# A change to a kernel

A Trainium2 kernel in Tile for eight cores. Each change is traced through the code before it is run; then its result is given, and at the end why.

## The inputs

From the reference program:

~~~python
kernel_name = 'mk_prb_d1_jaxref_r4_e54384'
_drawn_inputs = setup_float32
def setup_float32(seed: int=0):
    np.random.seed(seed)
    _w = jnp.asarray
    def _L0_attn_setup():
        import jax, jax.numpy as jnp
        import numpy as np
        NUM_HEADS = 16
        ROPE_BASE = 10000.0
        def _rotate_half(x):
            xr = x.reshape(*x.shape[:-1], -1, 2)
            x1, x2 = (xr[..., 0], xr[..., 1])
            return jnp.stack((-x2, x1), axis=-1).reshape(x.shape)
        def _rope(x):
            hd = x.shape[-1]
            n = x.shape[-2]
            inv_freq = 1.0 / ROPE_BASE ** (jnp.arange(0, hd, 2, dtype=jnp.float32) / hd)
            freqs = jnp.outer(jnp.arange(n, dtype=jnp.float32), inv_freq)
            freqs = jnp.repeat(freqs, 2, axis=-1)
            return x * jnp.cos(freqs) + _rotate_half(x) * jnp.sin(freqs)
        key = jax.random.key(0)
        k0, k1, k2 = jax.random.split(key, 3)
        B, N, D = (2, 512, 256)
        X = jax.random.normal(k0, (B, N, D), jnp.float32)
        Wqkv = jax.random.normal(k1, (D, 3 * D), jnp.float32) * D ** (-0.5)
        Wout = jax.random.normal(k2, (D, D), jnp.float32) * D ** (-0.5)
        bout = jnp.zeros((D,), jnp.float32)
        return {'X': X, 'Wqkv': Wqkv, 'Wout': Wout, 'bout': bout}
    _L0_attn_in = _L0_attn_setup()
    def _L0_ffn_setup():
        import jax, jax.numpy as jnp
        import numpy as np
        NUM_TRUE = 8
        NUM_NULL = 2
        NUM_EXPERTS = NUM_TRUE + NUM_NULL
        TOP_K = 2
        key = jax.random.key(0)
        k0, k1, k2 = jax.random.split(key, 3)
        B, S, D = (4, 512, 256)
        inputs = jax.random.normal(k0, (B, S, D), dtype=jnp.float32)
        gate_w = jax.random.normal(k1, (NUM_EXPERTS, D), dtype=jnp.float32) * 0.02
        gate_b = jnp.zeros((NUM_EXPERTS,), dtype=jnp.float32)
        expert_w = jax.random.normal(k2, (NUM_TRUE, D, D), dtype=jnp.float32) * 0.02
        expert_b = jnp.zeros((NUM_TRUE, D), dtype=jnp.float32)
        return {'inputs': inputs, 'gate_w': gate_w, 'gate_b': gate_b, 'expert_w': expert_w, 'expert_b': expert_b}
    _L0_ffn_in = _L0_ffn_setup()
    _d = {'L0_attn_X': _L0_attn_in['X'], 'L0_attn_Wqkv': _L0_attn_in['Wqkv'], 'L0_attn_Wout': _L0_attn_in['Wout'], 'L0_attn_bout': _L0_attn_in['bout'], 'L0_ffn_gate_w': _L0_ffn_in['gate_w'], 'L0_ffn_gate_b': _L0_ffn_in['gate_b'], 'L0_ffn_expert_w': _L0_ffn_in['expert_w'], 'L0_ffn_expert_b': _L0_ffn_in['expert_b']}
    _x0 = _d['L0_attn_X']
    _d['L0_attn_X'] = jax.random.normal(jax.random.fold_in(jax.random.key(0), 1), (2, 2048, 256), dtype=_x0.dtype)
    del _x0
    return _d
def setup_float32(seed=0):
    import zlib
    import numpy as np
    out = dict(_drawn_inputs(seed))
    spreads = {'L0_attn_bout': (0.0, 0.1), 'L0_ffn_gate_b': (0.0, 0.1), 'L0_ffn_expert_b': (0.0, 0.1)}
    factors = {}
    for name, (base, spread) in spreads.items():
        noise = np.random.default_rng([zlib.crc32(name.encode()), seed]).standard_normal(out[name].shape)
        drawn = base * np.exp(spread * noise) if base else spread * noise
        out[name] = jnp.asarray(drawn.astype(out[name].dtype))
    for name, factor in factors.items():
        out[name] = (out[name] * factor).astype(out[name].dtype)
    return out
def setup_inputs():
    return {k: jnp.asarray(v).astype(jnp.bfloat16) for k, v in setup_float32(0).items()}
~~~

## The kernel

This version passes the check below.

~~~python
import contextlib
import numpy as np
import ml_dtypes
import concourse.bass as bass
import concourse.tile as tile
from concourse import mybir
F32 = mybir.dt.float32
BF16 = mybir.dt.bfloat16
ALU = mybir.AluOpType
ACTF = mybir.ActivationFunctionType
AX = mybir.AxisListType
N = 2048
D = 256
GROUPS = [list(range(8))]
PIECES = [(0, 512), (512, 512), (1024, 512), (1536, 384), (1920, 128)]
SUBS = [(0, 0, 256), (0, 256, 256), (1, 512, 512), (2, 1024, 512), (3, 1536, 384), (4, 1920, 128)]
def input_shard_spec():
    return {"L0_attn_X": ("core_a", None, None)}
def _tables():
    inv = 1.0 / 10000.0 ** (np.arange(0, 16, 2, dtype=np.float32) / 16)
    fr = np.outer(np.arange(N, dtype=np.float32), inv)
    fr = np.repeat(fr, 2, axis=-1)
    half = np.concatenate([np.cos(fr), np.sin(fr)], axis=1).T
    rope = np.tile(half, (4, 1)).astype(ml_dtypes.bfloat16)
    i = np.arange(128)
    ident = np.eye(128, dtype=np.float32)
    tri = (i[None, :] >= i[:, None]).astype(np.float32)
    fold = ((i[:, None] // 32 == i[None, :] // 32) & (i[:, None] % 16 == i[None, :] % 16)).astype(np.float32)
    ones = np.ones((128, 128), np.float32)
    sel = ((i[:, None] % 32 == 16) & (i[:, None] // 32 == np.arange(4)[None, :])).astype(np.float32)
    consts = np.concatenate([ident, fold, tri, ones, sel], axis=1).astype(ml_dtypes.bfloat16)
    return rope, consts
def _plan():
    lanes = []
    for h in range(4):
        lane = [[]]
        full = room = 384
        for si, (pi, q0, qw) in enumerate(SUBS):
            for kb in range((q0 + qw) // 128):
                a = max(q0, 128 * kb)
                while a < q0 + qw:
                    w = min(room, q0 + qw - a)
                    lane[-1].append((pi, h, kb, a, w, full - room))
                    a += w
                    room -= w
                    if room == 0:
                        lane.append([])
                        room = full
            if si < 2:
                full = room = (448, 512)[si]
        if not lane[-1]:
            lane.pop()
        lanes.append(lane)
    banks = [lanes[h][r] for r in range(len(lanes[0])) for h in range(4)]
    width = [b[-1][5] + b[-1][4] for b in banks]
    groups, i, odd = [], 0, 0
    while i < len(banks):
        n = 1
        while n < 3 - odd and i + n < len(banks) and width[i + n] == width[i]:
            n += 1
        groups.append((banks[i:i + n], width[i]))
        i += n
        odd ^= 1
    return groups
def kernel(tc: tile.TileContext, ins: dict, outs: list) -> None:
    nc = tc.nc
    ET = mybir.EngineType
    x_d = ins["L0_attn_X"]
    wqkv_d = ins["L0_attn_Wqkv"]
    wout_d = ins["L0_attn_Wout"]
    bout_d = ins["L0_attn_bout"]
    gw_d = ins["L0_ffn_gate_w"]
    gb_d = ins["L0_ffn_gate_b"]
    ew_d = ins["L0_ffn_expert_w"]
    eb_d = ins["L0_ffn_expert_b"]
    out_d = outs[0]
    rope_np, const_np = _tables()
    rope_dd = nc.inline_tensor(rope_np, name="rope_tab")
    const_dd = nc.inline_tensor(const_np, name="const_tab")
    scratch = nc.dram_tensor("c_scratch", [8, 512], BF16)
    st = contextlib.ExitStack()
    with st:
        const = st.enter_context(tc.tile_pool(name="const", bufs=1))
        work = st.enter_context(tc.tile_pool(name="work", bufs=2))
        ppool = st.enter_context(tc.tile_pool(name="ppool", bufs=5))
        ps_s = st.enter_context(tc.psum_pool(name="ps_s", bufs=1))
        ps_o = st.enter_context(tc.psum_pool(name="ps_o", bufs=1))
        ps_m = st.enter_context(tc.psum_pool(name="ps_m", bufs=2))
        st.enter_context(tc.manual_schedule())
        X = const.tile([128, 16, 256], BF16, name="X")
        xv = x_d[0, :, :].rearrange("(n p) d -> p n d", p=128)
        cst = const.tile([128, 516], BF16, name="cst")
        rope = const.tile([128, N], BF16, name="rope")
        wfull = const.tile([128, 2, 3, 4, 64], BF16, name="wfull")
        warm = const.tile([128, 1], F32, name="warm")
        wsrc = const.tile([128, 512], BF16, name="wsrc")
        VA = const.tile([128, 16, 4, 32], BF16, name="VA")
        woutp = const.tile([128, 4, 256], BF16, name="woutp")
        xo = const.tile([128, 4, 256], BF16, name="xo")
        gw = const.tile([10, 256], BF16, name="gw")
        gb = const.tile([128, 10], BF16, name="gb")
        ebias = const.tile([9, 256], BF16, name="ebias")
        ew = const.tile([128, 8, 2, 256], BF16, name="ew")
        nc.vector.memset(wsrc[:], 0.0)
        nc.vector.memset(warm[:], 0.0)
        nc.sync.dma_start(out=X[:, 0:2, :], in_=xv[:, 0:2, :])
        nc.scalar.dma_start(out=cst[:, 0:256], in_=const_dd[:, 0:256])
        nc.sync.dma_start(out=X[:, 2:4, :], in_=xv[:, 2:4, :])
        nc.scalar.dma_start(out=wfull[:].rearrange("p k s g c -> p k (s g c)"), in_=wqkv_d[:, :].rearrange("(k p) n -> p k n", p=128))
        nc.sync.dma_start(out=rope[:, 0:512], in_=rope_dd[:, 0:512])
        nc.sync.dma_start(out=X[:, 4:8, :], in_=xv[:, 4:8, :])
        nc.scalar.activation(out=warm[:], in_=warm[:], func=ACTF.Exp)
        ga = nc.scalar.partition_id() % 4
        nc.sync.dma_start(out=cst[:, 256:516], in_=const_dd[:, 256:516])
        nc.sync.dma_start(out=rope[:, 512:1024], in_=rope_dd[:, 512:1024])
        nc.gpsimd.memset(VA[:], 1.0)
        gpool = nc.gpsimd.partition_id() % 4
        nc.vector.memset(woutp[:], 0.0)
        bdve = nc.vector.partition_id() // 4
        osend = [const.tile([128, 2, 512], BF16, name="osend%d" % c) for c in range(3)]
        for c in range(3):
            nc.vector.memset(osend[c][:], 0.0)
        gs = nc.sync.partition_id() % 4
        nc.sync.dma_start(out=xo[:], in_=x_d[0, :, :].rearrange("(c g p) d -> p c g d", g=4, p=128)[:, :, bass.ds(gs, 1), :].squeeze(2))
        nc.sync.dma_start(out=X[:, 8:12, :], in_=xv[:, 8:12, :])
        nc.sync.dma_start(out=gw[:], in_=gw_d[:, :])
        nc.sync.dma_start(out=gb[:], in_=gb_d[:].partition_broadcast(128))
        nc.sync.dma_start(out=rope[:, 1024:2048], in_=rope_dd[:, 1024:2048])
        nc.sync.dma_start(out=X[:, 12:16, :], in_=xv[:, 12:16, :])
        nc.sync.dma_start(out=ebias[0:8, :], in_=eb_d[:, :])
        nc.sync.dma_start(out=ebias[8:9, :], in_=bout_d[:].rearrange("(o d) -> o d", o=1))
        nc.sync.dma_start(out=ew[:], in_=ew_d[:, :, :].rearrange("e (k p) n -> p e k n", p=128))
        wo_v = wout_d[:, :].rearrange("(g h i) n -> h i g n", g=4, h=4)
        for h in range(4):
            nc.sync.dma_start(out=woutp[32 * h:32 * h + 16, :, :], in_=wo_v[h])
        ident = cst[:, 0:128]
        fold = cst[:, 128:256]
        tri = cst[:, 256:384]
        ones = cst[:, 384:512]
        sel = cst[:, 512:516]
        wps = ps_o.tile([128, 512], F32, name="OT")
        def dummy(n):
            for _ in range(n):
                nc.tensor.matmul(wps[:], lhsT=wsrc[:, 0:128], rhs=wsrc[:], start=True, stop=True)
        dummy(14)
        wqk = const.tile([128, 2, 8, 2, 8, 2], BF16, name="wqk")
        wv = const.tile([128, 2, 64], BF16, name="wv")
        def wslice(s, g):
            return wfull[:, :, s, bass.ds(g, 1), :].squeeze(2)
        def wprep_act(s, g):
            r = wslice(s, g)
            nc.scalar.copy(out=wqk[:, :, 4 * s:4 * s + 4, 0].rearrange("p k h i t -> p k h (i t)"), in_=r.rearrange("p k (h i) -> p k h i", h=4))
            rt = r.rearrange("p k (h i t) -> p k h i t", h=4, t=2)
            nc.scalar.mul(out=wqk[:, :, 4 * s:4 * s + 4, 1, :, 0], in_=rt[:, :, :, :, 1], mul=-1.0)
            nc.scalar.copy(out=wqk[:, :, 4 * s:4 * s + 4, 1, :, 1], in_=rt[:, :, :, :, 0])
        wqk_f = wqk[:].rearrange("p k a b c d -> p k (a b c d)")
        XT = const.tile([128, 2, N], BF16, name="XT")
        QK = const.tile([128, 2, N], BF16, name="QK")
        KT = const.tile([128, N], BF16, name="KT")
        QT = QK[:, 0, :]
        stats = const.tile([128, 16, 6], F32, name="stats")
        mv = const.tile([128, 16, 2], F32, name="mv")
        rstd = const.tile([128, 16], F32, name="rstd")
        nmr = const.tile([128, 16], F32, name="nmr")
        ve = const.tile([128, 16], F32, name="ve")
        mhalf = const.tile([128, 4], F32, name="mhalf")
        nc.vector.memset(mhalf[:], -0.5)
        def rows(i):
            return X[:, i, :]
        def ln_stats(i0, n):
            for i in range(i0, i0 + n):
                nc.vector.bn_stats(out=stats[:, i, :], in_=rows(i))
            for i in range(i0, i0 + n):
                nc.vector.bn_aggr(out=mv[:, i, :], in_=stats[:, i, :])
        def ln_rstd(i0, n):
            nc.vector.tensor_scalar(out=ve[:, i0:i0 + n], in0=mv[:, i0:i0 + n, 1], scalar1=1e-5, scalar2=None, op0=ALU.add)
            nc.gpsimd.tensor_tensor(out=rstd[:, i0:i0 + n], in0=ve[:, i0:i0 + n], in1=mhalf[:, 0:n], op=ALU.pow)
        def ln_dve(i, dst):
            nc.vector.tensor_scalar(out=dst, in0=rows(i), scalar1=mv[:, i, 0:1], scalar2=rstd[:, i:i + 1], op0=ALU.subtract, op1=ALU.mult)
        def ln_pool(i0, n, dst):
            nc.gpsimd.tensor_tensor(out=nmr[:, i0:i0 + n], in0=mv[:, i0:i0 + n, 0], in1=rstd[:, i0:i0 + n], op=ALU.mult)
            nc.gpsimd.tensor_scalar(out=nmr[:, i0:i0 + n], in0=nmr[:, i0:i0 + n], scalar1=-1.0, scalar2=None, op0=ALU.mult)
            for i in range(i0, i0 + n):
                nc.gpsimd.tensor_scalar(out=dst[:, i - i0, :], in0=rows(i), scalar1=rstd[:, i:i + 1], scalar2=nmr[:, i:i + 1], op0=ALU.mult, op1=ALU.add)
        def transposes(src, n):
            tp = ps_m.tile([128, 2, 128 * n], BF16, name="misc")
            for j in range(n):
                for k in range(2):
                    nc.tensor.transpose(tp[:, k, 128 * j:128 * j + 128], src[:, j, 128 * k:128 * k + 128], ident)
            return tp
        def proj(dst, s, t0, tw):
            for k in range(2):
                nc.tensor.matmul(dst, lhsT=wqk_f[:, k, 128 * s:128 * s + 128], rhs=XT[:, k, t0:t0 + tw], start=(k == 0), stop=(k == 1))
        def vproj(n0, n):
            vp = ps_m.tile([128, n, 64], F32, name="misc")
            for j in range(n):
                for k in range(2):
                    nc.tensor.matmul(vp[:, j, :], lhsT=XT[:, k, 128 * (n0 + j):128 * (n0 + j) + 128], rhs=wv[:, k, :], start=(k == 0), stop=(k == 1))
            return vp
        def vcopy(vp, n0, n):
            nc.vector.tensor_copy(out=VA[:, n0:n0 + n, :, 0:16], in_=vp[:].rearrange("p j (h i) -> p j h i", h=4))
        def ropemul(s, ps, t0, tw):
            nc.vector.tensor_tensor(out=QK[:, s, t0:t0 + tw], in0=ps, in1=rope[:, t0:t0 + tw], op=ALU.mult)
        stats_done = [0]
        def stats_gen(n0, xn):
            ln_stats(n0, 2)
            yield 0.95, 0, 1
            ln_stats(n0 + 2, 2)
            ln_rstd(n0, 4)
            ln_pool(n0, 4, xn)
            stats_done[0] += 1
            yield 1.0, 0, 1
        def chunk_gen(t0, xn):
            n0, tw = t0 // 128, 512
            for hf in range(2):
                tp = transposes(xn[:, 2 * hf:2 * hf + 2, :], 2)
                nc.vector.tensor_copy(out=XT[:, :, t0 + 256 * hf:t0 + 256 * hf + 256], in_=tp[:])
                yield 0.35, 0.25, 1
            pk = ps_m.tile([128, tw], F32, name="misc")
            proj(pk[:], 1, t0, tw)
            ropemul(1, pk[:], t0, tw)
            yield 0.6, 0.5, 1
            pf = ps_m.tile([128, tw], F32, name="misc")
            nc.tensor.matmul(pf[:], lhsT=fold, rhs=QK[:, 1, t0:t0 + tw], start=True, stop=True)
            nc.vector.tensor_copy(out=KT[:, t0:t0 + tw], in_=pf[:])
            yield 0.6, 0.25, 1
            pq = ps_m.tile([128, tw], F32, name="misc")
            proj(pq[:], 0, t0, tw)
            ropemul(0, pq[:], t0, tw)
            yield 0.6, 0.5, 1
            vp = vproj(n0, 4)
            vcopy(vp, n0, 4)
            yield 0.35, 0.3, 1
        every = {pi: const.tile([128, 8, PIECES[pi][1]], BF16, name="every%d" % pi) for pi in (3, 4)}
        orecv = [const.tile([128, 8, 128], BF16, name="orecv%d" % c) for c in range(3)]
        y_all = [const.tile([128, 8, 256], BF16, name="y_all%d" % c) for c in range(3)]
        f_last = const.tile([128, 8, 256], BF16, name="f_last")
        f_mine = const.tile([128, 4, 256], BF16, name="f_mine")
        turn = [0]
        def next_stream():
            turn[0] += 1
            return "s%d" % (turn[0] % 3)
        def gather(dst, src):
            with tc.collective(replica_groups=GROUPS, shared_outs=[dst], sems=1, stream=next_stream()) as cc:
                (recv,) = cc.sems
                cc.remote_dma_broadcast_einops(dst, src, remote_sem=recv, repeat="R p f -> S p R f")
                cc.wait_inc(recv, 16, acquire=[dst])
        def exchange(dst, src):
            with tc.collective(replica_groups=GROUPS, shared_outs=[dst], sems=1, stream=next_stream()) as cc:
                (recv,) = cc.sems
                cc.remote_dma_broadcast_einops(dst, src, remote_sem=recv, rearrange="R p S f -> S p R f")
                cc.wait_inc(recv, 16, acquire=[dst])
        def finish_gen(pi, osb):
            q0, qw = PIECES[pi]
            nt = qw // 128
            lt = ps_m.tile([128, nt, 4], F32, name="misc")
            for j in range(nt):
                nc.tensor.matmul(lt[:, j, :], lhsT=osb[:, 128 * j:128 * j + 128], rhs=sel, start=True, stop=True)
            rl = work.tile([128, 4, 4, 1], F32, name="rl")
            nc.vector.reciprocal(out=rl[:, 0:nt, :, 0], in_=lt[:])
            rx = work.tile([128, 4, 4, 32], BF16, name="rx")
            nc.vector.tensor_copy(out=rx[:, 0:nt], in_=rl[:, 0:nt].to_broadcast([128, nt, 4, 32]))
            yield 0.6, 0.2, 1
            rb = ps_m.tile([128, 512], F32, name="misc")
            for j in range(nt):
                nc.tensor.matmul(rb[:, 128 * j:128 * j + 128], lhsT=rx[:, j].rearrange("p h i -> p (h i)"), rhs=ident, start=True, stop=True)
            if pi < 3:
                nc.vector.tensor_tensor(out=osend[pi][:, bass.ds(bdve, 1), :].squeeze(1), in0=osb[:], in1=rb[:], op=ALU.mult)
                exchange(orecv[pi][:], osend[pi][:].rearrange("p b (g f) -> p (b g) f", g=4))
            else:
                otn = work.tile([128, 512], BF16, name="otn")
                nc.vector.tensor_tensor(out=otn[:, 0:qw], in0=osb[:, 0:qw], in1=rb[:, 0:qw], op=ALU.mult)
                gather(every[pi][:], otn[:, 0:qw])
            yield 0.6, 0.2, 1
        def own_gen(c):
            while not f_done[0]:
                yield 0, 0, 1
            w = ps_m.tile([128, 256], F32, name="misc")
            for r in range(8):
                nc.tensor.matmul(w[:], lhsT=orecv[c][:, r, :], rhs=woutp[:, r % 4, :], start=(r == 0), stop=(r == 7))
            y = work.tile([128, 256], BF16, name="y_own")
            nc.vector.tensor_tensor(out=y[:], in0=w[:], in1=f_mine[:, c, :], op=ALU.add)
            gather(y_all[c][:], y[:])
            for b in range(2):
                nc.sync.dma_start(out=out_d[b, 512 * c:512 * c + 512, :].rearrange("(g p) d -> p g d", p=128), in_=y_all[c][:, 4 * b:4 * b + 4, :])
            yield 0.35, 0.9, 1
        def out_tile(pi, j, y, w):
            q0, qw = PIECES[pi]
            jc = (q0 + 128 * j) // 128 % 4
            for b in range(2):
                for gg in range(4):
                    nc.tensor.matmul(w[:, b, :], lhsT=every[pi][:, 4 * b + gg, 128 * j:128 * j + 128], rhs=woutp[:, gg, :], start=(gg == 0), stop=(gg == 3))
            nc.vector.tensor_tensor(out=y[:, j], in0=w, in1=f_last[:, jc:jc + 5:4, :], op=ALU.add)
            nc.sync.dma_start(out=out_d[:, q0 + 128 * j:q0 + 128 * j + 128, :].rearrange("b p d -> p b d"), in_=y[:, j])
        def out_gen(pi):
            nt = PIECES[pi][1] // 128
            y = work.tile([128, nt, 2, 256], BF16, name="y%d" % nt)
            for j in range(nt):
                w = ps_m.tile([128, 2, 256], F32, name="misc")
                out_tile(pi, j, y, w[:])
                yield 0.6, 0.9, 1
        def ffn_gen():
            while stats_done[0] < 2:
                yield 0, 0, 1
            mvo = const.tile([128, 4, 2], F32, name="mvo")
            rso = const.tile([128, 4], F32, name="rso")
            nc.gpsimd.tensor_copy(out=mvo[:], in_=mv[:].rearrange("p (c g) s -> p c g s", g=4)[:, :, bass.ds(gpool, 1), :].squeeze(2))
            nc.gpsimd.tensor_copy(out=rso[:], in_=rstd[:].rearrange("p (c g) -> p c g", g=4)[:, :, bass.ds(gpool, 1)].squeeze(2))
            xnT = const.tile([128, 2, 512], BF16, name="xnT")
            xrT = const.tile([128, 2, 512], BF16, name="xrT")
            tp = transposes(xo, 4)
            nc.vector.tensor_copy(out=xrT[:], in_=tp[:])
            yield 0.6, 0.5, 1
            gp = ps_m.tile([128, 2, 10], BF16, name="misc")
            for k in range(2):
                nc.tensor.transpose(gp[:, k, :], gw[:, 128 * k:128 * k + 128], ident[0:10, 0:10])
            gwT = const.tile([128, 2, 10], BF16, name="gwT")
            nc.vector.tensor_copy(out=gwT[:], in_=gp[:])
            yield 0.1, 0.1, 1
            lp = ps_m.tile([128, 5, 10], F32, name="misc")
            for j in range(4):
                for k in range(2):
                    nc.tensor.matmul(lp[:, j, :], lhsT=xrT[:, k, 128 * j:128 * j + 128], rhs=gwT[:, k, :], start=(k == 0), stop=(k == 1))
            for k in range(2):
                nc.tensor.matmul(lp[:, 4, :], lhsT=ones, rhs=gwT[:, k, :], start=(k == 0), stop=(k == 1))
            lraw = const.tile([128, 5, 10], F32, name="lraw")
            nc.vector.tensor_copy(out=lraw[:], in_=lp[:])
            lg = const.tile([128, 4, 10], F32, name="lg")
            lm = const.tile([128, 4, 10], F32, name="lm")
            top = const.tile([128, 4, 8], F32, name="top")
            rep = const.tile([128, 4, 10], F32, name="rep")
            pool = nc.gpsimd
            pool.tensor_tensor(out=lm[:], in0=lraw[:, 4:5, :].to_broadcast([128, 4, 10]), in1=mvo[:, :, 0:1].to_broadcast([128, 4, 10]), op=ALU.mult)
            pool.tensor_tensor(out=lm[:], in0=lraw[:, 0:4, :], in1=lm[:], op=ALU.subtract)
            pool.tensor_tensor(out=lm[:], in0=lm[:], in1=rso[:].unsqueeze(2).to_broadcast([128, 4, 10]), op=ALU.mult)
            pool.tensor_tensor(out=lg[:], in0=lm[:], in1=gb[:].unsqueeze(1).to_broadcast([128, 4, 10]), op=ALU.add)
            yield 0.1, 0.2, 1
            for j in range(4):
                nc.vector.max(out=top[:, j, :], in_=lg[:, j, :])
            pe = const.tile([128, 4, 10], F32, name="pe")
            pool.tensor_tensor(out=pe[:], in0=lg[:], in1=top[:, :, 0:1].to_broadcast([128, 4, 10]), op=ALU.subtract)
            pool.memset(top[:, :, 2:8], 3.0e38)
            yield 0.4, 0, 1
            for j in range(4):
                nc.vector.match_replace(out=rep[:, j, :], in_to_replace=top[:, j, :], in_values=lg[:, j, :], imm_value=-3.0e38)
            nc.vector.tensor_tensor(out=rep[:], in0=rep[:], in1=lg[:], op=ALU.not_equal)
            nc.scalar.activation(out=pe[:], in_=pe[:], func=ACTF.Exp)
            pool.tensor_tensor(out=pe[:], in0=pe[:], in1=rep[:], op=ALU.mult)
            yield 0.5, 0, 2
            den = const.tile([128, 4, 1], F32, name="den")
            dz = const.tile([128, 4, 1], F32, name="dz")
            nc.vector.reduce_sum(out=den[:], in_=pe[:, :, 0:8], axis=AX.X)
            nc.vector.scalar_tensor_tensor(out=dz[:], in0=den[:], scalar=0.0, in1=den[:], op0=ALU.is_equal, op1=ALU.add)
            nc.vector.reciprocal(out=dz[:], in_=dz[:])
            cw = const.tile([128, 4, 8], BF16, name="cw")
            pool.tensor_tensor(out=cw[:], in0=pe[:, :, 0:8], in1=dz[:].to_broadcast([128, 4, 8]), op=ALU.mult)
            cT = const.tile([9, 512], BF16, name="cT")
            pool.memset(cT[:], 1.0)
            yield 0.5, 0, 2
            cp = ps_m.tile([8, 512], BF16, name="misc")
            for j in range(4):
                nc.tensor.transpose(cp[:, 128 * j:128 * j + 128], cw[:, j, :], ident)
            nc.vector.tensor_copy(out=cT[0:8, :], in_=cp[:])
            nc.sync.dma_start(out=scratch[:, :], in_=cT[0:8, :])
            cb = const.tile([128, 8, 512], BF16, name="cb")
            for e in range(0, 8, 4):
                nc.sync.dma_start(out=cb[:, e:e + 4], in_=scratch[e:e + 4, :].partition_broadcast(128))
            yield 0.35, 0.3, 4
            while not done_chunks[0]:
                yield 0, 0, 1
            for k in range(2):
                nc.sync.dma_start(out=xnT[:, k, :].rearrange("p (c t) -> p c t", c=4), in_=XT[:, k, :].rearrange("p (c g t) -> p c g t", c=4, g=4)[:, :, bass.ds(gs, 1), :].squeeze(2))
            yield 0, 0, 3
            xs = const.tile([128, 8, 2, 512], BF16, name="xs")
            def scale(j, e0, eng):
                t = slice(128 * j, 128 * j + 128)
                eng.tensor_tensor(out=xs[:, e0:e0 + 4, :, t], in0=xnT[:, :, t].unsqueeze(1).to_broadcast([128, 4, 2, 128]), in1=cb[:, e0:e0 + 4, t].unsqueeze(2).to_broadcast([128, 4, 2, 128]), op=ALU.mult)
            scale(2, 4, pool)
            scale(3, 4, pool)
            scale(0, 0, nc.vector)
            yield 0.6, 0, 1
            for j in range(4):
                fp = ps_m.tile([128, 256], F32, name="misc")
                nc.tensor.matmul(fp[:], lhsT=cT[:, 128 * j:128 * j + 128], rhs=ebias[:], start=True, stop=False)
                for e in range(8):
                    for k in range(2):
                        nc.tensor.matmul(fp[:], lhsT=xs[:, e, k, 128 * j:128 * j + 128], rhs=ew[:, e, k, :], start=False, stop=(e == 7 and k == 1))
                    if e == 1 and j < 2:
                        scale(j, 4, nc.vector)
                    if e == 5 and j < 3:
                        scale(j + 1, 0, nc.vector)
                    yield 0.6 * (e == 1 and j < 2 or e == 5 and j < 3), 0.27, 0
                nc.vector.tensor_tensor(out=f_mine[:, j, :], in0=fp[:], in1=xo[:, j, :], op=ALU.add)
                yield 0.35, 0.0, 1
            gather(f_last[:], f_mine[:, 3, :])
            f_done[0] = True
            yield 0, 0, 1
        groups = _plan()
        units = []
        total = {}
        for gi, (banks, w) in enumerate(groups):
            for bi, bank in enumerate(banks):
                for si, u in enumerate(bank):
                    units.append((u[0], gi, si, bi, u))
                    total[u[0:2]] = total.get(u[0:2], 0) + 1
        units.sort(key=lambda t: t[0:4])
        row_of, row_end = {}, []
        flat = [(gi, u) for gi, (banks, w) in enumerate(groups) for bank in banks for u in [bank]]
        for i, (gi, bank) in enumerate(flat):
            for u in bank:
                row_of[u] = i // 4
            if i % 4 == 3:
                row_end.append(gi)
        si_row = row_of.get
        left = {pi: sum(1 for t in units if t[0] == pi) for pi in range(len(PIECES))}
        done = {}
        S_t, P_t = {}, {}
        def fill(g):
            banks, width = groups[g]
            S = ps_s.tile([128, 3 - g % 2, 512], F32, name="S%d" % (g % 2))
            for si in range(max(len(b) for b in banks)):
                for bi, bank in enumerate(banks):
                    if si >= len(bank):
                        continue
                    (pi, h, kb, a, w, off) = bank[si]
                    nc.tensor.matmul(S[:, bi, off:off + w], lhsT=KT[32 * h:32 * h + 32, 128 * kb:128 * kb + 128], rhs=QT[32 * h:32 * h + 32, a:a + w], start=True, stop=True)
            S_t[g] = S
        def expo(g):
            banks, width = groups[g]
            P = ppool.tile([128, 3 - g % 2, 512], BF16, name="P%d" % (g % 2))
            nb = len(banks)
            nc.scalar.activation(out=P[:, 0:nb, 0:width], in_=S_t.pop(g)[:, 0:nb, 0:width], func=ACTF.Exp, scale=0.25)
            P_t[g] = P
        def mask(g):
            banks, width = groups[g]
            P = P_t[g]
            diag = [[off for (pi, h, kb, a, w, off) in bank if a == 128 * kb] for bank in banks]
            bi, nb, cost = 0, len(banks), 0.0
            while bi < nb:
                e = bi + 1
                while e < nb and diag[e] == diag[bi]:
                    e += 1
                for o in diag[bi]:
                    v = P[:, bi:e, o:o + 128]
                    nc.vector.tensor_tensor(out=v, in0=v, in1=tri.unsqueeze(1).to_broadcast([128, e - bi, 128]), op=ALU.mult)
                    cost += 0.06 + 0.07 * (e - bi)
                bi = e
            return cost
        cur = {"pi": 0, "OT": None, "pos": 0}
        def pv(g):
            lanes = [[], [], [], []]
            while cur["pos"] < len(units):
                pi, gi, si, bi, u = units[cur["pos"]]
                if row_end[si_row(u)] > g or pi != cur["pi"]:
                    break
                lanes[u[1]].append(units[cur["pos"]])
                cur["pos"] += 1
            batch = [lane[i] for i in range(max(map(len, lanes))) for lane in lanes if i < len(lane)]
            for pi, gi, si, bi, u in batch:
                if cur["OT"] is None:
                    cur["OT"] = ps_o.tile([128, 512], F32, name="OT")
                (_, h, kb, a, w, off) = u
                c0 = a - PIECES[pi][0]
                seen = done.get((pi, h), 0)
                nc.tensor.matmul(cur["OT"][32 * h:32 * h + 32, c0:c0 + w], lhsT=VA[:, kb, h, :], rhs=P_t[gi][:, bi, off:off + w], start=(seen == 0), stop=(seen + 1 == total[pi, h]), tile_position=(0, 32 * h), skip_group_check=True)
                done[pi, h] = seen + 1
                left[pi] -= 1
            pi = cur["pi"]
            if pi < len(PIECES) and left[pi] == 0:
                qw = PIECES[pi][1]
                osb = work.tile([128, 512], BF16, name="osb")
                nc.vector.tensor_copy(out=osb[:, 0:qw], in_=cur["OT"][:, 0:qw])
                cur["pi"] += 1
                cur["OT"] = None
                return pi, osb
            return None
        wprep_act(1, ga)
        wprep_act(0, ga)
        nc.scalar.copy(out=wv[:], in_=wslice(2, ga))
        xnA, xnB, xnC, xnD = [work.tile([128, 2, 256], BF16, name="xn" + c) for c in "ABCD"]
        def norm2(i0, xn):
            for j in range(2):
                ln_dve(i0 + j, xn[:, j, :])
        def xt_act(xn, t0):
            tp = transposes(xn, 2)
            nc.scalar.copy(out=XT[:, :, t0:t0 + 256], in_=tp[:])
        ln_stats(0, 2)
        ln_rstd(0, 2)
        ln_stats(2, 2)
        ln_rstd(2, 2)
        norm2(0, xnA)
        xt_act(xnA, 0)
        norm2(2, xnB)
        xt_act(xnB, 256)
        SA = ps_s.tile([128, 3, 512], F32, name="S0")
        SQ = ps_s.tile([128, 2, 512], F32, name="S1")
        proj(SA[:, 0, 0:256], 1, 0, 256)
        proj(SQ[:, 0, 0:256], 0, 0, 256)
        ln_stats(4, 2)
        ln_rstd(4, 2)
        ropemul(1, SA[:, 0, 0:256], 0, 256)
        ropemul(0, SQ[:, 0, 0:256], 0, 256)
        dummy(2)
        nc.tensor.matmul(SA[:, 1, 0:256], lhsT=fold, rhs=QK[:, 1, 0:256], start=True, stop=True)
        nc.scalar.copy(out=KT[:, 0:256], in_=SA[:, 1, 0:256])
        KB = ps_m.tile([128, 256], F32, name="misc")
        proj(KB[:], 1, 256, 256)
        proj(SQ[:, 1, 0:256], 0, 256, 256)
        norm2(4, xnC)
        ropemul(1, KB[:], 256, 256)
        ropemul(0, SQ[:, 1, 0:256], 256, 256)
        fill(0)
        expo(0)
        FB = ps_m.tile([128, 256], F32, name="misc")
        nc.tensor.matmul(FB[:], lhsT=fold, rhs=QK[:, 1, 256:512], start=True, stop=True)
        nc.scalar.copy(out=KT[:, 256:512], in_=FB[:])
        fill(1)
        expo(1)
        xt_act(xnC, 512)
        ln_stats(6, 2)
        ln_rstd(6, 2)
        dummy(2)
        fill(2)
        def kq(t0):
            for s_ in (1, 0):
                p = ps_m.tile([128, 256], F32, name="misc")
                proj(p[:], s_, t0, 256)
                ropemul(s_, p[:], t0, 256)
        def fold_act(t0):
            p = ps_m.tile([128, 256], F32, name="misc")
            nc.tensor.matmul(p[:], lhsT=fold, rhs=QK[:, 1, t0:t0 + 256], start=True, stop=True)
            nc.scalar.copy(out=KT[:, t0:t0 + 256], in_=p[:])
        kq(512)
        norm2(6, xnD)
        expo(2)
        dummy(1)
        fold_act(512)
        xt_act(xnD, 768)
        fill(3)
        expo(3)
        dummy(1)
        kq(768)
        mask(0)
        vcopy(vproj(0, 4), 0, 4)
        fold_act(768)
        mask(1)
        fill(4)
        vcopy(vproj(4, 4), 4, 4)
        mask(2)
        active = []
        done_chunks, f_done = [False], [False]
        def add(gen, slot, wait=0):
            active.append([gen, slot + wait])
        def zip_gen(a, b):
            for r in a:
                yield r
                yield next(b)
            yield from b
        xn2 = work.tile([128, 4, 256], BF16, name="xn2")
        xn3 = work.tile([128, 4, 256], BF16, name="xn3")
        def seq(a, b):
            yield from a
            yield 0, 0, 2
            yield from b
        c2 = seq(stats_gen(8, xn2), chunk_gen(1024, xn2))
        c3 = chunk_gen(1536, xn3)
        ffn = ffn_gen()
        need = {2: c2, 3: c3}
        add(c2, 4)
        add(stats_gen(12, xn3), 5)
        add(ffn, 7)
        add(c3, 14)
        def force(gen):
            for _ in gen:
                pass
            active[:] = [a for a in active if a[0] is not gen]
            if gen is c3:
                done_chunks[0] = True
        G = len(groups)
        dve = pe_t = last_slot = 0.0
        held = False
        for g in range(4, G + 1):
            if g + 1 < G:
                for c in {u[3] // 512 for bank in groups[g + 1][0] for u in bank}:
                    if c in need:
                        force(need.pop(c))
                fill(g + 1)
            if g < G:
                expo(g)
            slot = 0.05 + 0.427 * (len(groups[g][0]) if g < G else 1)
            dve = max(0.0, dve - last_slot) + mask(g - 1)
            pe_t = max(0.0, pe_t - last_slot) + 0.3
            last_slot = slot
            f = None
            if g >= G - 4 or g % 2 == 0 or held:
                before = cur["pos"]
                f = pv(g - 2 if g < G - 1 else g - 1)
                pe_t += (0.11 + 0.045 * (cur["pos"] - before)) if cur["pos"] > before else 0.0
                held = f is not None
            if f is not None:
                if f[0] < 3:
                    add(finish_gen(*f), g + 4)
                    add(own_gen(f[0]), g + 12)
                else:
                    active.insert(0, [finish_gen(*f), g + 1])
                dve += 0.6
            switched = False
            for item in list(active):
                while item[1] <= g and dve < slot + 0.2 and pe_t < slot + 0.15:
                    try:
                        d, p, wait = next(item[0])
                        dve += d
                        pe_t += p + 0.11 * (p > 0 and not switched)
                        switched = switched or p > 0
                        item[1] = g + wait
                    except StopIteration:
                        active.remove(item)
                        if item[0] is c3:
                            done_chunks[0] = True
                        break
        while active:
            force(active[0][0])
        while cur["pi"] < len(PIECES):
            f = pv(G)
            force(finish_gen(*f))
        for pi in (3, 4):
            force(out_gen(pi))
~~~

## The check

Each version is built for the chip and then run in the instruction-level simulator with its race detector on. The run must end, and the outputs must be finite and agree with the reference within bounds. A version can fail by a data race, a semaphore race, a deadlock, NaN or inf, wrong values, a read of memory that it has not written, or a refusal by the build. The simulator fills memory that was never written with NaN and refuses most reads of bytes that still belong to an earlier tile. Tile gives a tile its slot at its first write; tiles of one tag take their slots in the order in which the code first writes them, while other ready work may be reordered; a deadlock over slots is found when the kernel is built.

## Change 1, to the kernel above

~~~diff
--- before.py
+++ after.py
@@ -13,6 +13,7 @@
 D = 256
 GROUPS = [list(range(8))]
 PIECES = [(0, 512), (512, 512), (1024, 512), (1536, 384), (1920, 128)]
+LIMIT = (4.0 * 60.0) ** 2
 SUBS = [(0, 0, 256), (0, 256, 256), (1, 512, 512), (2, 1024, 512), (3, 1536, 384), (4, 1920, 128)]
 def input_shard_spec():
     return {"L0_attn_X": ("core_a", None, None)}
@@ -28,7 +29,10 @@
     fold = ((i[:, None] // 32 == i[None, :] // 32) & (i[:, None] % 16 == i[None, :] % 16)).astype(np.float32)
     ones = np.ones((128, 128), np.float32)
     sel = ((i[:, None] % 32 == 16) & (i[:, None] // 32 == np.arange(4)[None, :])).astype(np.float32)
-    consts = np.concatenate([ident, fold, tri, ones, sel], axis=1).astype(ml_dtypes.bfloat16)
+    own = (i[:, None] // 32 == np.arange(4)[None, :]).astype(np.float32)
+    low = ((i % 32) < 16).astype(np.float32)
+    hot = ((i % 32) == 16).astype(np.float32)
+    consts = np.concatenate([ident, fold, tri, ones, sel, own, fold * low[None, :], low[:, None], hot[:, None]], axis=1).astype(ml_dtypes.bfloat16)
     return rope, consts
 def _plan():
     lanes = []
@@ -89,7 +93,7 @@
         st.enter_context(tc.manual_schedule())
         X = const.tile([128, 16, 256], BF16, name="X")
         xv = x_d[0, :, :].rearrange("(n p) d -> p n d", p=128)
-        cst = const.tile([128, 516], BF16, name="cst")
+        cst = const.tile([128, 650], BF16, name="cst")
         rope = const.tile([128, N], BF16, name="rope")
         wfull = const.tile([128, 2, 3, 4, 64], BF16, name="wfull")
         warm = const.tile([128, 1], F32, name="warm")
@@ -111,7 +115,7 @@
         nc.sync.dma_start(out=X[:, 4:8, :], in_=xv[:, 4:8, :])
         nc.scalar.activation(out=warm[:], in_=warm[:], func=ACTF.Exp)
         ga = nc.scalar.partition_id() % 4
-        nc.sync.dma_start(out=cst[:, 256:516], in_=const_dd[:, 256:516])
+        nc.sync.dma_start(out=cst[:, 256:650], in_=const_dd[:, 256:650])
         nc.sync.dma_start(out=rope[:, 512:1024], in_=rope_dd[:, 512:1024])
         nc.gpsimd.memset(VA[:], 1.0)
         gpool = nc.gpsimd.partition_id() % 4
@@ -138,6 +142,8 @@
         tri = cst[:, 256:384]
         ones = cst[:, 384:512]
         sel = cst[:, 512:516]
+        own = cst[:, 516:520]
+        fold16 = cst[:, 520:648]
         wps = ps_o.tile([128, 512], F32, name="OT")
         def dummy(n):
             for _ in range(n):
@@ -395,6 +401,101 @@
             gather(f_last[:], f_mine[:, 3, :])
             f_done[0] = True
             yield 0, 0, 1
+        flag = const.tile([1, 1], mybir.dt.int32, name="flag")
+        bound = const.tile([128, 4, 2], F32, name="bound")
+        def guard_gen():
+            for c in range(4):
+                while c > 1 and chunks_done[0] < c - 1:
+                    yield 0, 0, 1
+                sq = work.tile([128, 2, 512], BF16, name="sq")
+                v = QK[:, 0, 512 * c:512 * c + 512]
+                nc.gpsimd.tensor_tensor(out=sq[:, 0], in0=v, in1=v, op=ALU.mult)
+                v = KT[:, 512 * c:512 * c + 512]
+                nc.gpsimd.tensor_tensor(out=sq[:, 1], in0=v, in1=v, op=ALU.mult)
+                yield 0, 0, 2
+                np_ = ps_m.tile([128, 4, 2, 4], F32, name="misc")
+                for j in range(4):
+                    for t in range(2):
+                        nc.tensor.matmul(np_[:, j, t, :], lhsT=sq[:, t, 128 * j:128 * j + 128], rhs=own, start=True, stop=True)
+                nc.vector.reduce_max(out=bound[:, c, :], in_=np_[:].rearrange("p j t h -> p t j h"), axis=AX.XY)
+                yield 0.2, 0.5, 1
+            bm = const.tile([128, 2], BF16, name="bm")
+            nc.vector.reduce_max(out=bm[:], in_=bound[:].rearrange("p c t -> p t c"), axis=AX.X)
+            bp = ps_m.tile([1, 2, 128], F32, name="misc")
+            for t in range(2):
+                nc.tensor.matmul(bp[:, t, :], lhsT=bm[:, t:t + 1], rhs=ident, start=True, stop=True)
+            b2 = const.tile([1, 2], F32, name="b2")
+            nc.vector.reduce_max(out=b2[:], in_=bp[:], axis=AX.X)
+            nc.vector.tensor_scalar(out=flag[:], in0=b2[:, 0:1], scalar1=b2[:, 1:2], scalar2=LIMIT, op0=ALU.mult, op1=ALU.is_gt)
+            yield 0.5, 0.1, 1
+        def true_max_path(g, osbs):
+            lowhot = const.tile([128, 2], F32, name="lowhot")
+            nc.vector.tensor_copy(out=lowhot[:], in_=cst[:, 648:650])
+            for t0 in range(0, N, 512):
+                p = ps_m.tile([128, 512], F32, name="misc")
+                nc.tensor.matmul(p[:], lhsT=fold16, rhs=QT[:, t0:t0 + 512], start=True, stop=True)
+                nc.vector.tensor_copy(out=QT[:, t0:t0 + 512], in_=p[:])
+                v = KT[:, t0:t0 + 512]
+                nc.vector.tensor_scalar(out=v, in0=v, scalar1=lowhot[:, 0:1], scalar2=lowhot[:, 1:2], op0=ALU.mult, op1=ALU.add)
+            tq = ps_m.tile([128, 128], F32, name="misc")
+            nc.tensor.matmul(tq[:], lhsT=tri, rhs=ident, start=True, stop=True)
+            neg = const.tile([128, 128], F32, name="neg")
+            nc.vector.tensor_scalar(out=neg[:], in0=tq[:], scalar1=-1.0, scalar2=3.0e38, op0=ALU.add, op1=ALU.mult)
+            mx = const.tile([128, 16, 4, 5], F32, name="mx")
+            dg = const.tile([128, 128], F32, name="dg")
+            nc.vector.memset(mx[:], -3.0e38)
+            for i in range(16):
+                for h in range(4):
+                    r = slice(32 * h, 32 * h + 32)
+                    for c in range(i // 4 + 1):
+                        w = min(512, 128 * (i + 1) - 512 * c)
+                        p = ps_m.tile([128, 512], F32, name="misc")
+                        nc.tensor.matmul(p[:, 0:w], lhsT=QT[r, 128 * i:128 * i + 128], rhs=KT[r, 512 * c:512 * c + w], start=True, stop=True)
+                        if c == i // 4:
+                            w -= 128
+                            nc.vector.tensor_tensor(out=dg[:], in0=p[:, w:w + 128], in1=neg[:], op=ALU.add)
+                            nc.vector.reduce_max(out=mx[:, i, h, 4:5], in_=dg[:], axis=AX.X)
+                        if w > 0:
+                            nc.vector.reduce_max(out=mx[:, i, h, c:c + 1], in_=p[:, 0:w], axis=AX.X)
+            m = const.tile([128, 16, 4], F32, name="m")
+            nc.vector.reduce_max(out=m[:], in_=mx[:], axis=AX.X)
+            for i in range(16):
+                mrow = work.tile([128, 4, 32], BF16, name="mrow")
+                nc.vector.memset(mrow[:], 0.0)
+                nc.vector.tensor_scalar(out=mrow[:, :, 16], in0=m[:, i, :], scalar1=-1.0, scalar2=None, op0=ALU.mult)
+                p = ps_m.tile([128, 128], F32, name="misc")
+                nc.tensor.matmul(p[:], lhsT=mrow[:].rearrange("p h i -> p (h i)"), rhs=ident, start=True, stop=True)
+                v = QT[:, 128 * i:128 * i + 128]
+                nc.vector.tensor_tensor(out=v, in0=v, in1=p[:], op=ALU.add)
+            def scores(dst, bank):
+                for (pi, h, kb, a, w, off) in bank:
+                    nc.tensor.matmul(dst[:, off:off + w], lhsT=KT[32 * h:32 * h + 32, 128 * kb:128 * kb + 128], rhs=QT[32 * h:32 * h + 32, a:a + w], start=True, stop=True)
+            def probs(dst, bank):
+                p = ps_m.tile([128, 512], F32, name="misc")
+                scores(p, bank)
+                for (pi, h, kb, a, w, off) in bank:
+                    nc.scalar.activation(out=dst[:, off:off + w], in_=p[:, off:off + w], func=ACTF.Exp, scale=0.25)
+                    if a == 128 * kb:
+                        nc.vector.tensor_tensor(out=dst[:, off:off + 128], in0=dst[:, off:off + 128], in1=tri, op=ALU.mult)
+            OT = cur["OT"]
+            for pi in range(cur["pi"] + 1):
+                seen = {}
+                for (pj, gi, si, bi, u) in units[:cur["pos"]]:
+                    if pj != pi:
+                        continue
+                    (_, h, kb, a, w, off) = u
+                    ptmp = work.tile([128, 512], BF16, name="ptmp")
+                    probs(ptmp, [u])
+                    c0 = a - PIECES[pi][0]
+                    seen[h] = seen.get(h, 0) + 1
+                    nc.tensor.matmul(OT[32 * h:32 * h + 32, c0:c0 + w], lhsT=VA[:, kb, h, :], rhs=ptmp[:, off:off + w], start=(seen[h] == 1), stop=(seen[h] == total[pi, h]), tile_position=(0, 32 * h), skip_group_check=True)
+                if pi in osbs:
+                    nc.vector.tensor_copy(out=osbs[pi][:, 0:PIECES[pi][1]], in_=OT[:, 0:PIECES[pi][1]])
+            for gi in sorted({t[1] for t in units[cur["pos"]:] if t[1] < g}):
+                for bi, bank in enumerate(groups[gi][0]):
+                    probs(P_t[gi][:, bi, :], bank)
+            for bi, bank in enumerate(groups[g][0]):
+                scores(S_t[g][:, bi, :], bank)
         groups = _plan()
         units = []
         total = {}
@@ -468,7 +569,7 @@
             pi = cur["pi"]
             if pi < len(PIECES) and left[pi] == 0:
                 qw = PIECES[pi][1]
-                osb = work.tile([128, 512], BF16, name="osb")
+                osb = work.tile([128, 512], BF16, name="osb", bufs=3)
                 nc.vector.tensor_copy(out=osb[:, 0:qw], in_=cur["OT"][:, 0:qw])
                 cur["pi"] += 1
                 cur["OT"] = None
@@ -570,16 +671,33 @@
         add(stats_gen(12, xn3), 5)
         add(ffn, 7)
         add(c3, 14)
+        guard = guard_gen()
+        chunks_done, guard_done = [0], [False]
+        add(guard, 9)
+        def finished(gen):
+            if gen in (c2, c3):
+                chunks_done[0] += 1
+                done_chunks[0] = chunks_done[0] == 2
+            if gen is guard:
+                guard_done[0] = True
         def force(gen):
             for _ in gen:
                 pass
             active[:] = [a for a in active if a[0] is not gen]
-            if gen is c3:
-                done_chunks[0] = True
+            finished(gen)
         G = len(groups)
+        pending, checked = {}, False
         dve = pe_t = last_slot = 0.0
         held = False
         for g in range(4, G + 1):
+            if not checked and cur["OT"] is not None and guard_done[0]:
+                checked = True
+                unsafe = nc.values_load(flag[:], engines=[ET.PE, ET.Activation, ET.DVE], min_val=0, max_val=1)
+                with tc.If(unsafe > 0):
+                    true_max_path(g, pending)
+                for pi in pending:
+                    add(finish_gen(pi, pending[pi]), g + 1 + pi)
+                    add(own_gen(pi), g + 8 + pi)
             if g + 1 < G:
                 for c in {u[3] // 512 for bank in groups[g + 1][0] for u in bank}:
                     if c in need:
@@ -598,7 +716,9 @@
                 pe_t += (0.11 + 0.045 * (cur["pos"] - before)) if cur["pos"] > before else 0.0
                 held = f is not None
             if f is not None:
-                if f[0] < 3:
+                if not checked:
+                    pending[f[0]] = f[1]
+                elif f[0] < 3:
                     add(finish_gen(*f), g + 4)
                     add(own_gen(f[0]), g + 12)
                 else:
@@ -615,8 +735,7 @@
                         item[1] = g + wait
                     except StopIteration:
                         active.remove(item)
-                        if item[0] is c3:
-                            done_chunks[0] = True
+                        finished(item[0])
                         break
         while active:
             force(active[0][0])
~~~

### Trace

1. Hunks in order.
   - `LIMIT` is 57600.
   - `consts` gains `own` (4 columns), `fold16` (128), `low` and `hot` (1 each); `cst` grows from 516 to 650 columns with its DMA, and new views are taken.
   - `guard_gen` adds tiles `sq`, `bound`, `bm`, `b2`, `flag` and `misc` PSUM tiles.
   - `true_max_path` rewrites QT, KT, OT, `osbs`, pending `P_t` and `S_t[g]`.
   - `osb` gets bufs=3.
   - `finished` replaces the `done_chunks` assignments and counts `chunks_done`.
   - The main loop loads `flag`, enters `tc.If`, and holds back `finish_gen`/`own_gen` in `pending`.

2. Constants. 516+4+128+2 = 650, matching `cst[:, 256:650]`. `own` is 516:520, `fold16` 520:648, and the `lowhot` source is 648:650. Every byte is loaded by one of the two DMAs before use.

3. Does `finished` count a chunk twice? `need` loses an entry only in the `force(need.pop(c))` line, so a generator that ended by itself is forced again, and `chunks_done[0] += 1` is not idempotent. The group plan decides.
   - Lanes have one row of 384, two of 448, then rows of 512. Banks 0-3 form groups 0 (3) and 1 (1); banks 4-11 form groups 2, 3, 4 (3, 2, 3); from bank 12 to bank 131 each pair of groups holds 5 banks, odd groups 2.
   - Piece 1 takes 6.5 rows from row 3, so queries from 1024 begin in row 9, bank 36. Groups 5-12 hold banks 12-31, g13 32-33, g14 34-36. The force of `c2` comes at g=13.
   - `c2` starts at g=4 with waits 1, 1, 2, then six steps at earliest g=8 to 13. The force runs before the active loop at g=13, so `c2` cannot have ended by itself. It counts once: `chunks_done` = 1.

4. `c3` starts at g=14 and has six steps, so it may end by itself near g=20, giving 2 and `done_chunks` True. Queries from 1536 begin in row 20, bank 80, group 32, so the second count comes at g=31: `chunks_done` = 3 and `3 == 2` sets `done_chunks` back to False. Who still reads it? Only `while not done_chunks[0]` in `ffn_gen`. That generator starts at 7, reaches the loop near g=19 by its waits 1, 1, 1, 1, 2, 2, 4, and sits ahead of `c3` in `active`, so it passes a slot or so after `c3` ends, about ten slots before 31. The guard tests `<`, so 3 does no harm. The reset is fragile, but met only after its reader has passed.

5. Guard reads. c=0 and 1 read QK[:,0] and KT in 0:1024, written in the prologue by `ropemul`, `KT` copies and `fold_act`. c=2 waits for one chunk and c=3 for two, so 1024:1536 and 1536:2048 are written first in program order. Pool reads only SBUF in `tensor_tensor`; PSUM `np_` is read by DVE. `np_` is 32 fp32, one bank; eight single start=True matmuls on separate columns accumulate nothing, so clearing of bits by the next one costs nothing, as the Trainium skill's PSUM page explains. `rearrange("p j t h -> p t j h")` reduced over XY gives [128,2]. `bp` is [1,2,128], reduced to [1,2]. All four `bound` rows are written before `bm`.

6. Flag value. q entries are about unit normal in 16 dimensions: squared norm near 16, maximum perhaps 50. KT holds each folded value twice, so perhaps 100. The product of some thousands stays under 57600. The flag is 0 and the branch is skipped. bf16 rounding does not alter that.

7. Does the loop reach the check with an open OT? By its waits alone the guard starts at 9: sq at 9, product at 11, 12/14, 15/17, then after `c3` about 21/23, end about 25 at the earliest. Piece 0 leaves at pv of row 2 (group 4), g=6; piece 1 at row 9, bank 39, group 16, g=18; piece 2 at bank 79, group 32, g=34. So two `osb` tiles wait, three at most if the guard is late, and bufs=3 holds them. Piece 3 leaves only near g=51.

8. Is the branch legal when built? Its instructions are on PE, ACT and DVE only, the three engines named in `values_load`. Each `misc` tile there is consumed before the next is needed. `P_t[gi]` for unread units with gi < g were written by `expo(g-1)` or earlier and are read later by pv; `S_t[g]` was filled one trip before. OT, QT, KT and `osbs` all have later readers, so none is freed inside. DVE operations use at most one PSUM input. Matmul outputs are at most 512 fp32.

9. Logic of the branch, for completeness: `fold16` puts the summed q in rows 0-15, KT keeps rows 0-15 and a one in row 16, and minus the maximum is added there. The scale 0.25 then applies to the difference. A second `mask(g-1)` multiplies by 0/1 again, which is harmless.

10. Can `own_gen(c)` run before the held-back exchange, reading unwritten `orecv`? Finish slots are g+1+pi, own slots g+8+pi, and finish stands earlier in `active`. The ffn's wait-0 yields can use up PE budget, but each j ends in `yield 0.35, 0.0, 1`, leaving room four times before `f_done`. Own 0 and 1 spin until `f_done`. Finish 0 needs two steps, finish 1 two more; the `f_done` slot grants another. By estimate the exchange is issued first; the tail `force(active[0][0])` keeps the same order.

11. Space. Added: `cst` 268 B, `osb` 1024, `sq` 4096, `ptmp` 2048, `mrow` 512, `neg` 512, `dg` 512, `mx` 1280, `m` 256 and small ones: about 10.5 KB. Const about 130 KB, work about 38 KB and P tiles 25.6 KB sum to under 200 KB, below about 213 KB. PSUM stays 3+2+1+2 = 8 banks, with no new tag.

12. Forecast. No certain fault was found. The riskiest points are the double count of `c3`, closed by the ffn having passed its loop well before g=31, and the delayed exchanges, closed by list order and `while not f_done[0]`. The chief residual risk is how the build handles tiles and releases within `tc.If`. A pass is expected.

Verdict before the run: it passes the check (chance of passing: 75 in 100).

### Result

The version passed the check.

## Why change 1 passed

A near version deadlocked:

~~~text
concourse.bass_interp.DeadlockException: Deadlock detected!
Tile osb_2594 (needed by I-2595, InstTensorCopy from kernel.py::573) is waiting for a slot of tag 'osb' (without tag= or offset=, a tile's tag is its name) of pool 'work' (bufs=2); all of that tag's slots are held by osb_453, osb_754.
Tile OT_2607 (needed by I-2608, InstMatmult from kernel.py::566) is waiting for a slot of tag 'OT' (without tag= or offset=, a tile's tag is its name) of pool 'ps_o' (bufs=1); all of that tag's slots are held by OT_768.
If the tiles on a line above must be live at the same time, raise bufs= for their tag or give some of them another tag.
[cut]
~~~

From that version to this one:

~~~diff
--- before.py
+++ after.py
@@ -570,5 +570,5 @@
             if pi < len(PIECES) and left[pi] == 0:
                 qw = PIECES[pi][1]
-                osb = work.tile([128, 512], BF16, name="osb")
+                osb = work.tile([128, 512], BF16, name="osb", bufs=3)
                 nc.vector.tensor_copy(out=osb[:, 0:qw], in_=cur["OT"][:, 0:qw])
                 cur["pi"] += 1
~~~

The change delays the readers of `osb`. Before it, each of pieces 0 to 2 got `add(finish_gen(*f), g + 4)` as soon as it was copied out. Now `pending[f[0]] = f[1]` keeps the tile until the guard's flag is checked, because `true_max_path` may rewrite it and `finish_gen` reads it only afterwards.

By the plan, piece 0 is copied out at g=6, piece 1 at g=18 and piece 2 at g=34. The guard waits for `c3`, so it ends about g=25 at the earliest, and `finish_gen` then queues behind `ffn` in `active`. Three copies are therefore alive together.

The near version differs only in lacking `bufs=3`, so it took two slots from `work`. Its message says `osb_2594` waits while `osb_453` and `osb_754` hold both. Those are likely pieces 2, 0 and 1. `OT_2607` in turn waits for `OT_768`, likely piece 2's accumulator, which that copy must read first.

The rule comes from the settled slot behaviour, the message and `tc.manual_schedule()`: a tile takes its slot at its first write, and each engine keeps the order of the code, so with two slots the third copy cannot get its slot while both holders' last readers are written later on the same engine, behind it. The third slot removes that wait. A fourth copy comes near g=51, after piece 0's reads. In the starting kernel, two slots sufficed because each finish was queued at most four slots after its copy (four for pieces 0 to 2, one for the last two).

On a chip. No chip run of this version is shown, and a pass in the simulator leaves that open.

The trace in hindsight. The forecast was right. Step 7 decided it: "three at most if the guard is late, and bufs=3 holds them". The near run shows that three are indeed needed. The trace did not say that two slots would deadlock, and step 12 ranked other risks above this one.

The recounts agree: pieces end at g=6, 18 and 34, `c3` is counted again at g=31, and the added space is about 10.5 KB.

The pass settles for the checker that `tc.If` builds, that `ffn` left its loop before the count reached 3, and that the exchanges precede their use. Steps 7 and 10 rested on estimated slot costs. The branch of steps 8 and 9 was likely not run, since the flag should be 0.

To carry over. When a change under `tc.manual_schedule()` holds tiles back until a later check, count the tiles of that tag written before the last deferred reader of the first held tile in code order, and compare that with `bufs=`, including the time the readers spend queued behind other work.
